# A change to a kernel

A Trainium2 kernel in raw Bass. Each change is traced through the code before it is run; then its result is given, and at the end why.

## The inputs

From the reference program:

~~~python
kernel_name = 'mk_conv_seq_d4_conv_nhwc768_r4_d43897'
~~~

The reference program's inputs, by name, type and shape:

~~~text
x: float32 [4, 16, 16, 192]
L0_conv_norm1_scale: float32 [192]
L0_conv_norm1_bias: float32 [192]
L0_conv_qkv_w: float32 [192, 576]
L0_conv_qkv_b: float32 [576]
L0_conv_rel_pos_h: float32 [27, 16]
L0_conv_rel_pos_w: float32 [27, 16]
L0_conv_proj_w: float32 [192, 192]
L0_conv_proj_b: float32 [192]
L0_conv_norm2_scale: float32 [192]
L0_conv_norm2_bias: float32 [192]
L0_conv_fc1_w: float32 [192, 768]
L0_conv_fc1_b: float32 [768]
L0_conv_fc2_w: float32 [768, 192]
L0_conv_fc2_b: float32 [192]
L1_conv_w1: float32 [8, 24, 24, 2]
L1_conv_b1: float32 [8, 24, 2]
L1_conv_w2: float32 [8, 24, 24, 2]
L1_conv_b2: float32 [8, 24, 2]
L2_conv_ln1_w: float32 [192]
L2_conv_ln1_b: float32 [192]
L2_conv_qkv_w: float32 [192, 576]
L2_conv_qkv_b: float32 [576]
L2_conv_proj_w: float32 [192, 192]
L2_conv_proj_b: float32 [192]
L2_conv_rel_pos_h: float32 [27, 16]
L2_conv_rel_pos_w: float32 [27, 16]
L2_conv_ln2_w: float32 [192]
L2_conv_ln2_b: float32 [192]
L2_conv_fc1_w: float32 [192, 768]
L2_conv_fc1_b: float32 [768]
L2_conv_fc2_w: float32 [768, 192]
L2_conv_fc2_b: float32 [192]
L3_conv_w1: float32 [2, 8, 24, 24]
L3_conv_b1: float32 [2, 8, 24]
L3_conv_w2: float32 [2, 8, 24, 24]
L3_conv_b2: float32 [2, 8, 24]
~~~

## The kernel

This version passes the check below. Parts that the changes do not touch are left out, as marked.

~~~python
from contextlib import ExitStack
import numpy as np
import concourse.bass as bass
from concourse import mybir
F32 = mybir.dt.float32
ALU = mybir.AluOpType
ACT = mybir.ActivationFunctionType
AX = mybir.AxisListType.X
IMAGES, SIDE, CH = 4, 16, 192
WIN = 14
EDGE = SIDE - WIN
PLACES = SIDE * SIDE
TOKENS = IMAGES * PLACES
TILES = TOKENS // 128
HALF = CH // 2
HEADS, HD = 12, 16
QUADS = HEADS // 4
GROUP = HALF // HD
HID = 4 * CH
HID_TILES = HID // 128
CODES = 2 * IMAGES
BIAS_ROW = 4 * HD
CODE_ROW = BIAS_ROW + 2 * WIN
AUG = CODE_ROW + CODES
PAD_RIGHT = WIN * (WIN - EDGE)
PAD_LOW = PAD_RIGHT + EDGE * (WIN - EDGE)
KEYS = TOKENS + PAD_RIGHT + PAD_LOW
HW_ROWS = WIN // 2
HALF_WIN = HW_ROWS * WIN
MAIN = IMAGES * WIN * WIN
RIGHT = IMAGES * WIN * EDGE
LOW = IMAGES * EDGE * SIDE
BIG = 1e30
HALF_COLS = SIDE // 2 + 1
MODES = SIDE * HALF_COLS
MCHUNK = MODES // 2
LAMBDA = 0.01
EPS = (1e-6, 1e-5)
def _places():
    h, w = np.divmod(np.arange(PLACES), SIDE)
    return h, w
# ... lines 42 to 62 left out
def _query_codes():
    out = np.zeros((CODES, TOKENS), np.float32)
    for b in range(IMAGES):
        out[b, MAIN + b * WIN * EDGE:MAIN + (b + 1) * WIN * EDGE] = 1.0
        for r in range(EDGE):
            at = MAIN + RIGHT + (EDGE * b + r) * SIDE
            out[b, at:at + WIN] = 1.0
            out[IMAGES + b, at + WIN:at + SIDE] = 1.0
    return out
# ... lines 72 to 99 left out
PROJ = []
# ... lines 101 to 103 left out
PROJ += [("v", 0, 0, "act"), ("v", 1, 0, "dve"), ("v", 2, 0, "act"), ("v", 3, 0, "dve"), ("v", 4, 0, "dve")]
def taken_out(j):
    who = PROJ[j][3]
    return who, sum(p[3] == who for p in PROJ[:j + 1])
def job(kind, group, part):
    return [p[:3] for p in PROJ].index((kind, group, part))
UNITS = [(IMAGES + s, 4 * q + n) for q in range(QUADS) for s in range(2) for n in range(4)]
UNITS += [(b, h) for b in range(IMAGES) for h in range(HEADS)]
N_UNITS = len(UNITS)
S_RING = 4
TURN_RING = 3
P_RING = 4
T_RING = 7
TURN_LAG = 3
PV_LAG = 6
def o_job(u):
    b, h = UNITS[u]
    return (0 if b >= IMAGES else b + 1) * QUADS + h // 4
LAST = [max(u // 4 for u in range(N_UNITS) if o_job(u) == j) for j in range((IMAGES + 1) * QUADS)]
def turned_by(u):
    return ("dve", (u + 3) // 3) if u % 3 == 0 else ("act", u - u // 3)
class Named:
    pass
def build(nc, t, out):
    ctx = ExitStack()
    with ctx:
        def sb(name, shape):
            return ctx.enter_context(nc.sbuf_tensor(name, shape, F32))
        def sem(name):
            return ctx.enter_context(nc.semaphore(name))
        m = Named()
        m.bank = [ctx.enter_context(nc.psum_tensor(f"bank{i}", [128, 512], F32)) for i in range(8)]
        m.qaug = sb("qaug", [128, HEADS, TOKENS])
# ... lines 137 to 142 left out
        m.qW = m.norm_q[0:HALF, :].rearrange("p (a n) -> p a n", a=2)
# ... lines 144 to 152 left out
        m.qb4 = sb("qb4", [HALF, 2, 2])
# ... lines 154 to 156 left out
        def carve(base, at, rows, *dims):
            n = int(np.prod(dims))
            view = base[0:rows, at:at + n]
            names = "abcde"[:len(dims)]
            if len(dims) > 1:
                view = view.rearrange(f"p ({' '.join(names)}) -> p {' '.join(names)}",
                                      **{k: d for k, d in zip(names, dims)})
            return view, at + n
        m.qT, at = carve(arena, 0, HALF, 2, TOKENS)
        m.kT, at = carve(arena, at, HALF, 2, KEYS)
        m.relhT, at = carve(arena, at, GROUP * WIN, 2, TOKENS)
        m.relwT, at = carve(arena, at, GROUP * WIN, 2, TOKENS)
        m.oT, at = carve(arena, 0, 128, QUADS, TOKENS)
        m.hidT, _ = carve(arena, at, 128, HID_TILES, TOKENS)
        m.xf, at = carve(arena, 0, HALF, 2, 2, IMAGES * MODES)
# ... lines 172 to 179 left out
        m.ak, at = carve(arena, at, HALF, 2, IMAGES * MODES)
        qflat = m.qaug[:, :, :].rearrange("p a b -> p (a b)")
        m.o1n, at = carve(qflat, 0, HALF, 2, 2, IMAGES * MODES)
        m.o2k, at = carve(qflat, at, HALF, 2, IMAGES * MODES)
# ... lines 184 to 192 left out
        ATT = ("vecs", "qkv", "rel", "cols", "rows", "proj", "fc1", "fc2")
# ... lines 194 to 203 left out
        f3.b = sb("f3_b", [HALF, 2, 2, 2])
        x_loaded = [sem(f"x_loaded{b}") for b in range(IMAGES)]
        ident_loaded = sem("ident_loaded")
        aug_rows_loaded = sem("aug_rows_loaded")
        spectral_loaded = sem("spectral_loaded")
        spare_set = sem("spare_set")
        v_zeroed, q_zeroed = sem("v_zeroed"), sem("q_zeroed")
        o1_ones_set = sem("o1_ones_set")
        space_back_loaded = sem("space_back_loaded")
        weights_mixed = sem("weights_mixed")
        stored = sem("stored")
        def stage(name, takers="act dve"):
            s = Named()
            s.pe = sem(f"{name}_pe")
            s.act = sem(f"{name}_act") if "act" in takers else None
            s.dve = sem(f"{name}_dve") if "dve" in takers else None
            return s
        def attention_sems(l):
            s = Named()
            s.loaded = {n: sem(f"{n}{l}_loaded") for n in ("vecs", "qkv", "rel", "late")}
            s.proj_in, s.out_proj = stage(f"proj_in{l}"), stage(f"out_proj{l}", "dve")
            s.fc1, s.fc2 = stage(f"fc1{l}", "act"), stage(f"fc2{l}", "dve")
            s.ln = []
            for k in range(2):
                n = stage(f"ln{l}_{k}")
                n.stats, n.mean, n.var, n.std, n.rstd, n.done = (sem(f"ln{l}_{k}_{q}") for q in ("stats", "mean", "var", "std", "rstd", "done"))
                s.ln.append(n)
            s.qb_scaled, s.kpad_set, s.bias_added = sem(f"qb_scaled{l}"), sem(f"kpad_set{l}"), sem(f"bias_added{l}")
            s.q_ordered, s.y_ordered = sem(f"q_ordered{l}"), sem(f"y_ordered{l}")
            s.aug = [sem(f"aug{l}_{q}") for q in range(QUADS)]
            s.scores, s.max, s.probs = sem(f"scores{l}"), sem(f"max{l}"), sem(f"probs{l}")
            s.recip, s.normed, s.pv, s.oT_out = sem(f"recip{l}"), sem(f"normed{l}"), sem(f"pv{l}"), sem(f"oT_out{l}")
            s.turn = stage(f"turn{l}")
            return s
        A = [attention_sems(0), attention_sems(1)]
        S1 = Named()
        S1.fwd, S1.mlp1 = stage("s1_fwd"), stage("s1_mlp1")
        S1.mlp2, S1.inv = stage("s1_mlp2", "dve"), stage("s1_inv", "dve")
        S1.clipped = sem("s1_clipped")
        S3 = Named()
        S3.fwd, S3.flip, S3.chan, S3.mlp1 = stage("s3_fwd"), stage("s3_flip"), stage("s3_chan"), stage("s3_mlp1")
        S3.o2k, S3.o2nk = stage("s3_o2k", "act"), stage("s3_o2nk", "dve")
        S3.back, S3.inv = stage("s3_back"), stage("s3_inv", "dve")
        S3.mixed, S3.ef, S3.s, S3.clipped = sem("s3_mixed"), sem("s3_ef"), sem("s3_s"), sem("s3_clipped")
        S3.shrunk, S3.hef, S3.hs = sem("s3_shrunk"), sem("s3_hef"), sem("s3_hs")
        def raster(ap):
            return ap.rearrange("k (b r w) -> k b r w", b=IMAGES, r=SIDE)
        def main(ap):
            return ap[:, 0:MAIN].rearrange("k (b r w) -> k b r w", b=IMAGES, r=WIN)
        def right(ap):
            return ap[:, MAIN:MAIN + RIGHT].rearrange("k (b r w) -> k b r w", b=IMAGES, r=WIN)
        def low(ap):
            return ap[:, MAIN + RIGHT:TOKENS].rearrange("k (b r w) -> k b r w", b=IMAGES, r=EDGE)
        def to_window_order(copy, dst, src, lo, hi):
            top = min(hi, WIN)
            copy(main(dst)[:, :, lo:top], src[:, :, 0:top - lo, 0:WIN])
            last = copy(right(dst)[:, :, lo:top], src[:, :, 0:top - lo, WIN:SIDE])
            return copy(low(dst), src[:, :, top - lo:hi - lo, :]) if hi > WIN else last
        def to_window_columns(copy, dst, src, lo, hi):
            left = min(hi, WIN)
            copy(main(dst)[:, :, :, lo:left], src[:, :, 0:WIN, 0:left - lo])
            if hi > WIN:
                copy(right(dst), src[:, :, 0:WIN, left - lo:hi - lo])
            return copy(low(dst)[:, :, :, lo:hi], src[:, :, WIN:SIDE, :])
        def window(ap, s):
            return raster(ap)[:, :, 0:WIN, WIN:SIDE] if s == 0 else raster(ap)[:, :, WIN:SIDE, :]
        EDGE_TOKENS = (RIGHT, LOW)
        EDGE_AT = (MAIN, MAIN + RIGHT)
        EDGE_PADS = ((TOKENS, PAD_RIGHT), (TOKENS + PAD_RIGHT, PAD_LOW))
        def turned_size(u):
            b = UNITS[u][0]
            return (HALF_WIN, 4 * HALF_WIN) if b < IMAGES else (EDGE_TOKENS[b - IMAGES], EDGE_TOKENS[b - IMAGES])
        def wait_for(eng, st, who, n):
            eng.wait_ge(st.act if who == "act" else st.dve, n)
        KEY_PIECES = (((0, 0, 3), (1, 4, 5)), ((1, 6, 7), (2, 8, 11)))
        AUG_LANDED = [16 * (3 * 4 + sum(p[0] == quad for g in KEY_PIECES for p in g)) for quad in range(QUADS)]
        block = ctx.enter_context(nc.Block())
        @block.sync
        def _(sp):
            x_dram = t["x"].rearrange("b h w c -> b (h w) c").rearrange("b (t p) c -> b p t c", p=128)
            for b in range(IMAGES):
                sp.dma_start(m.x[:, b], x_dram[b]).then_inc(x_loaded[b], 16)
            sp.dma_start(c["ident"][:, :], t["ident"]).then_inc(ident_loaded, 16)
            def load(l, name, s):
                sp.dma_start(w[l][name][:], t[f"{name}{l}"]).then_inc(s, 16)
            for name in ("vecs", "qkv", "rel"):
                load(0, name, A[0].loaded[name])
            sp.dma_start(m.kaug[BIAS_ROW:AUG], t["key_rows"].unsqueeze(1).broadcast_to([AUG - BIAS_ROW, QUADS, KEYS]))\
              .then_inc(aug_rows_loaded, 16)
            sp.dma_start(m.qaug[CODE_ROW:AUG], t["query_codes"].unsqueeze(1).broadcast_to([CODES, HEADS, TOKENS]))\
              .then_inc(aug_rows_loaded, 16)
            sp.wait_ge(q_zeroed, 1)
            for name in ("rows", "cols", "proj", "fc1", "fc2"):
                load(0, name, A[0].loaded["late"])
            sp.dma_start(f1.w1[:, 0:2], t["f1_w1"]).then_inc(spectral_loaded, 16)
            sp.dma_start(f1.w2[:, 0:2], t["f1_w2"]).then_inc(spectral_loaded, 16)
            sp.dma_start(f1.b1[:], t["f1_b1"]).then_inc(spectral_loaded, 16)
            sp.dma_start(f3.w[:], t["f3_w"]).then_inc(spectral_loaded, 16)
            sp.dma_start(f3.b[:], t["f3_b"]).then_inc(spectral_loaded, 16)
            for name in ("space_fwd", "flip", "inverse", "chan_fwd", "chan_back"):
                sp.dma_start(c[name][:], t[name]).then_inc(spectral_loaded, 16)
            load(1, "vecs", A[1].loaded["vecs"])
            load(1, "rel", A[1].loaded["rel"])
            load(1, "cols", A[1].loaded["late"])
            for l in range(2):
                s = A[l]
                if l == 1:
                    sp.wait_ge(A[0].proj_in.pe, len(PROJ))
                    load(1, "qkv", s.loaded["qkv"])
                    sp.wait_ge(A[0].out_proj.pe, IMAGES)
                    load(1, "proj", s.loaded["late"])
                    sp.wait_ge(A[0].bias_added, 2 * IMAGES)
                    load(1, "rows", s.loaded["late"])
                    sp.wait_ge(A[0].fc1.pe, 2 * HID_TILES)
                    load(1, "fc1", s.loaded["late"])
                    sp.wait_ge(A[0].fc2.pe, IMAGES)
                    load(1, "fc2", s.loaded["late"])
                for g in range(2):
                    for kind in ("q", "k", "rel_h", "rel_w"):
                        if kind == "q":
                            sp.wait_ge(s.q_ordered, g + 1)
                        else:
                            wait_for(sp, s.proj_in, *taken_out(job(kind, g, 1)))
                        if kind == "k":
                            sp.wait_ge(s.kpad_set, g + 1)
                            for quad, first, last in KEY_PIECES[g]:
                                sp.dma_start(m.kaug[HD * (first % 4):HD * (last % 4 + 1), quad, :],
                                             m.kT[HD * (first % GROUP):HD * (last % GROUP + 1), g]).then_inc(s.aug[quad], 16)
                            continue
                        for n in range(GROUP):
                            head = GROUP * g + n
                            if kind == "q":
                                lo = HD * (head % 4)
                                sp.dma_start(m.qaug[lo:lo + HD, head, :], m.qW[HD * n:HD * (n + 1), g]).then_inc(s.aug[head // 4], 16)
                            else:
                                lo, src = (BIAS_ROW, m.relhT) if kind == "rel_h" else (BIAS_ROW + WIN, m.relwT)
                                sp.dma_start(m.qaug[lo:lo + WIN, head, :], src[n:GROUP * WIN:GROUP, g]).then_inc(s.aug[head // 4], 16)
                if l == 1:
                    sp.wait_ge(S1.inv.pe, IMAGES)
                    sp.dma_start(c["space_back"][:], t["space_back"]).then_inc(space_back_loaded, 16)
            out_dram = out.rearrange("b h w c -> b (h w) c").rearrange("b (t p) c -> b p t c", p=128)
            for b in range(IMAGES):
                sp.wait_ge(S3.inv.dve, b + 1)
                sp.dma_start(out_dram[b], m.xb[:, b]).then_inc(stored, 16)
            sp.wait_ge(stored, 16 * IMAGES)
        @block.gpsimd
        def _(pool):
            pool.memset(m.qaug[0:BIAS_ROW], 0.0).then_inc(q_zeroed, 1)
            pool.memset(m.v[:], 0.0).then_inc(v_zeroed, 1)
            def attention(l, x_ready):
                s = A[l]
                pool.wait_ge(s.loaded["vecs"], 16)
                for g in range(2):
                    if l == 1 and g == 0:
                        pool.wait_ge(S1.inv.pe, IMAGES)
                        pool.wait_ge(S1.inv.dve, IMAGES)
                    pool.tensor_copy(m.kT[:, g, TOKENS:KEYS], w[l]["vecs"][:, 6 + g:7 + g].broadcast_to([HALF, KEYS - TOKENS]))\
                        .then_inc(s.kpad_set, 1)
                pool.wait_ge(s.ln[0].act, 2)
                pool.wait_ge(s.ln[0].dve, 2)
                for half in range(2):
                    to_window_order(pool.tensor_copy, m.yW[:, half], raster(m.yT[:, half]), 0, SIDE).then_inc(s.y_ordered, 1)
                for g in range(2):
                    wait_for(pool, s.proj_in, *taken_out(job("q", g, 1)))
                    to_window_order(pool.tensor_copy, m.qW[:, g], raster(m.qT[:, g]), 0, SIDE).then_inc(s.q_ordered, 1)
                pool.wait_ge(s.loaded["late"], 16 * 5)
                for b in range(IMAGES):
                    x_ready(pool, b)
                    pool.tensor_tensor(m.xb[:, b], m.x[:, b], w[l]["rows"][:, 0:1].broadcast_to([128, 2, CH]), ALU.add)\
                        .then_inc(s.bias_added, 1)
                for u in range(N_UNITS):
                    n, cols = turned_size(u)
                    pool.wait_ge(s.recip, u + 1)
                    p, by = m.probs[0:n, u % P_RING, 0:cols], m.recip[0:n, u % P_RING]
                    if UNITS[u][0] < IMAGES:
                        p = p.rearrange("k (a n) -> k a n", a=2)
                        pool.tensor_tensor(p, p, by.unsqueeze(2).broadcast_to([n, 2, cols // 2]), ALU.mult).then_inc(s.normed, 1)
                    else:
                        pool.tensor_scalar(p, p, by[:, 0:1], None, ALU.mult).then_inc(s.normed, 1)
                for b in range(IMAGES):
                    pool.wait_ge(s.out_proj.dve, b + 1)
                    pool.tensor_tensor(m.xb[:, b], m.x[:, b], w[l]["rows"][:, 1:2].broadcast_to([128, 2, CH]), ALU.add)\
                        .then_inc(s.bias_added, 1)
            attention(0, lambda eng, b: eng.wait_ge(x_loaded[b], 16))
            pool.wait_ge(spectral_loaded, 16 * 10)
            pool.tensor_scalar(f1.w1[:, 2], f1.w1[:, 1], -1.0, None, ALU.mult).then_inc(weights_mixed, 1)
            pool.tensor_scalar(f1.w2[0:HALF, 2], f1.w2[0:HALF, 1], -1.0, None, ALU.mult).then_inc(weights_mixed, 1)
            pool.tensor_tensor(f3.mixw[:, :, 0], f3.w[:, :, 0], f3.w[:, :, 1], ALU.add).then_inc(weights_mixed, 1)
            pool.tensor_tensor(f3.mixw[:, :, 1], f3.w[:, :, 0], f3.w[:, :, 1], ALU.subtract).then_inc(weights_mixed, 1)
            pool.wait_ge(weights_mixed, 4)
            pool.tensor_scalar(f3.mixw[:], f3.mixw[:], 0.5, None, ALU.mult).then_inc(weights_mixed, 1)
            attention(1, lambda eng, b: eng.wait_ge(S1.inv.dve, b + 1))
        @block.tensor
        def _(pe):
            mm = nc.tensor.matmul
            def turn_norm(ln, bank0, g):
                for i in range(4):
                    pe.wait_ge(ln.done, 4 * g + i + 1)
                    for half in range(2):
                        last = nc.tensor.transpose(m.bank[bank0 + 2 * g + half][0:HALF, 128 * i:128 * (i + 1)],
                                                   m.xn[:, 4 * g + i, HALF * half:HALF * (half + 1)], c["ident"][:])
                        if i == 3:
                            last.then_inc(ln.pe, 1)
            def out_project(s, wl, b):
                pe.wait_ge(s.oT_out, QUADS * (b + 2))
                for tile in range(2):
                    for quad in range(QUADS):
                        at = PLACES * b + 128 * tile
                        last = mm(m.bank[b][:, CH * tile:CH * (tile + 1)], m.oT[:, quad, at:at + 128], wl["proj"][:, quad],
                                  start=quad == 0, stop=quad == QUADS - 1)
                last.then_inc(s.out_proj.pe, 1)
            def attention(l):
# ... lines 416 to 420 left out
                pe.wait_ge(s.loaded["rel"], 16)
                for j, (kind, g, part, _) in enumerate(PROJ):
                    if j >= 4:
                        wait_for(pe, s.proj_in, *taken_out(j - 4))
                    if j == 2:
                        turn_norm(s.ln[0], 0, 1)
# ... lines 427 to 429 left out
                    bank = m.bank[4 + j % 4]
                    if kind in "qk":
                        col = (0 if kind == "q" else CH) + HALF * g
                        for half in range(2):
                            last = mm(bank[0:HALF, :], wl["qkv"][:, half, col:col + HALF], m.yT[:, half, 512 * part:512 * (part + 1)],
                                      start=half == 0, stop=half == 1)
                    elif kind in ("rel_h", "rel_w"):
                        wait_for(pe, s.proj_in, *taken_out(job("q", g, 1)))
                        q = raster(m.qT[:, g])
                        for n in range(SIDE // 2):
                            at = SIDE // 2 * part + n
                            table = wl["rel"][:, 0 if kind == "rel_h" else 1, GROUP * (WIN - 1 - at % WIN):GROUP * (2 * WIN - 1 - at % WIN)]
                            last = mm(bank[0:GROUP * WIN, 64 * n:64 * (n + 1)], table, q[:, :, at, :] if kind == "rel_h" else q[:, :, :, at],
                                      start=True, stop=True)
                    else:
                        pe.wait_ge(s.y_ordered, 2)
                        for tile in range(2):
                            n = HALF_WIN if g < IMAGES else EDGE_TOKENS[tile]
                            at = HALF_WIN * (2 * g + tile) if g < IMAGES else EDGE_AT[tile]
                            for half in range(2):
                                last = mm(bank[0:n, CH * tile:CH * (tile + 1)], m.yW[:, half, at:at + n], wl["qkv"][:, half, 2 * CH:3 * CH],
                                          start=half == 0, stop=half == 1)
                    last.then_inc(s.proj_in.pe, 1)
                if l == 0:
                    pe.wait_ge(aug_rows_loaded, 16 * 2)
                for step in range(N_UNITS + PV_LAG):
                    if step < N_UNITS:
                        b, h = UNITS[step]
                        if step >= S_RING:
                            pe.wait_ge(s.probs, step - S_RING + 1)
                        if b == IMAGES and h % 4 == 0:
                            pe.wait_ge(s.aug[h // 4], AUG_LANDED[h // 4])
                        q, k = m.qaug[0:AUG, h], m.kaug[:, h // 4, 0:TOKENS]
                        bank = m.bank[step % S_RING]
                        if b < IMAGES:
                            keys = raster(k)[:, b, 0:WIN, 0:WIN]
                            for part in range(2):
                                at = HALF_WIN * (2 * b + part)
                                last = mm(bank[0:HALF_WIN, 2 * HALF_WIN * part:2 * HALF_WIN * (part + 1)], q[:, at:at + HALF_WIN], keys,
                                          start=True, stop=True)
                        else:
                            e = b - IMAGES
                            n, (pad_at, pads) = EDGE_TOKENS[e], EDGE_PADS[e]
                            asking = q[:, EDGE_AT[e]:EDGE_AT[e] + n]
                            mm(bank[0:n, 0:n], asking, window(k, e), start=True, stop=True)
                            last = mm(bank[0:n, n:n + pads], asking, m.kaug[:, h // 4, pad_at:pad_at + pads], start=True, stop=True)
                        last.then_inc(s.scores, 1)
                    if TURN_LAG <= step < N_UNITS + TURN_LAG:
                        u = step - TURN_LAG
                        b, h = UNITS[u]
                        if u == 0:
                            pe.wait_ge(s.proj_in.act, taken_out(job("v", 2, 0))[1])
                            pe.wait_ge(s.proj_in.dve, taken_out(job("v", 4, 0))[1])
                        pe.wait_ge(s.normed, u + 1)
                        if u >= TURN_RING:
                            wait_for(pe, s.turn, *turned_by(u - TURN_RING))
                        bank = m.bank[S_RING + u % TURN_RING]
                        if b < IMAGES:
                            for key in range(2):
                                for part in range(2):
                                    at = HALF_WIN * (2 * key + part)
                                    src = m.probs[0:HALF_WIN, u % P_RING, HALF_WIN * (2 * part + key):HALF_WIN * (2 * part + key + 1)]
                                    last = nc.tensor.transpose(bank[0:HALF_WIN, at:at + HALF_WIN], src, c["ident"][0:HALF_WIN, 0:HALF_WIN])
                        else:
                            n = EDGE_TOKENS[b - IMAGES]
# ... lines 495 to 586 left out
            def spectral3():
# ... lines 588 to 612 left out
                for j in range(8):
# ... lines 614 to 618 left out
                    o = m.bank[j % 4][0:HALF, 0:2 * MODES]
                    lo = slice(HALF * half, HALF * (half + 1))
                    mm(o, f3.mixw[:, 0, nk, lo], m.ak[:, half, cols], start=True, stop=False)
                    last = mm(o, f3.mixw[:, 0, 1 - nk, lo], m.an[:, half, cols], start=False, stop=True)
                    last.then_inc(S3.mlp1.pe, 1)
                for j in range(4):
                    half, g = divmod(j, 2)
                    pe.wait_ge(S3.mlp1.act, j + 1)
                    pe.wait_ge(S3.mlp1.dve, j + 1)
                    cols = slice(2 * MODES * g, 2 * MODES * (g + 1))
                    lo = slice(HALF * half, HALF * (half + 1))
                    o = m.bank[4 + j][0:HALF, 0:2 * MODES]
                    mm(o, f3.mixw[:, 1, 0, lo], m.o1n[0:HALF, half, 0, cols], start=True, stop=False)
                    last = mm(o, f3.mixw[:, 1, 1, lo], m.o1n[0:HALF, half, 1, cols], start=False, stop=True)
                    last.then_inc(S3.o2k.pe, 1)
                for j in range(4):
                    half, g = divmod(j, 2)
                    cols = slice(2 * MODES * g, 2 * MODES * (g + 1))
                    lo = slice(HALF * half, HALF * (half + 1))
                    o = m.bank[j][0:HALF, 0:2 * MODES]
                    mm(o, f3.mixw[:, 1, 0, lo], m.o1n[0:HALF, half, 1, cols], start=True, stop=False)
                    pe.wait_ge(S3.o2k.act, j + 1)
                    last = mm(o, f3.mixw[:, 1, 1, lo], m.o2k[:, half, cols], start=False, stop=True)
                    last.then_inc(S3.o2nk.pe, 1)
                for chunk in range(2):
# ... lines 644 to 666 left out
        def _(act):
            run = nc.scalar.activation
            def load_table(func):
                run(m.spare[:, 0:1], m.spare[:, 1:2], func)
            def root(ln, g):
                act.wait_ge(ln.var, g + 1)
                run(m.std[:, 4 * g:4 * g + 4], m.var[:, 4 * g:4 * g + 4], ACT.Sqrt).then_inc(ln.std, 1)
            def take_norm(wl, ln, bank0, col, g):
                act.wait_ge(ln.pe, 2 * g + 1)
                run(m.yT[:, 0, 512 * g:512 * (g + 1)], m.bank[bank0 + 2 * g][0:HALF, :], ACT.Identity,
                    scale=wl["vecs"][:, col:col + 1], bias=wl["vecs"][:, col + 2:col + 3]).then_inc(ln.act, 1)
            def attention(l):
                s, wl = A[l], w[l]
                load_table(ACT.Sqrt)
                for g in range(2):
                    root(s.ln[0], g)
                    act.wait_ge(s.loaded["vecs"], 16)
                    take_norm(wl, s.ln[0], 0, 0, g)
                act.wait_ge(s.qb_scaled, 1)
                act.wait_ge(s.loaded["late"], 16 * 5)
                for j, (kind, g, part, who) in enumerate(PROJ):
                    if who != "act":
                        continue
                    act.wait_ge(s.proj_in.pe, j + 1)
                    bank = m.bank[4 + j % 4]
                    if kind == "q":
                        ins = run(m.qT[:, g, 512 * part:512 * (part + 1)], bank[0:HALF, :], ACT.Identity, scale=HD ** -0.5,
                                  bias=m.qb4[:, l, g:g + 1])
                    elif kind == "rel_h":
                        ins = to_window_order(lambda dst, src: run(dst, src, ACT.Copy), m.relhT[:, g],
                                              bank[0:GROUP * WIN, :].rearrange("k (r b w) -> k b r w", r=8, b=IMAGES), 8 * part, 8 * part + 8)
                    else:
                        if l == 0 and g == 0:
                            act.wait_ge(v_zeroed, 1)
                        ins = run(m.v[0:HALF_WIN, 2 * g:2 * g + 2, :, 0:HD],
                                  bank[0:HALF_WIN, 0:2 * CH].rearrange("k (t h c) -> k t h c", t=2, c=HD), ACT.Copy)
                    ins.then_inc(s.proj_in.act, 1)
                load_table(ACT.Exp)
                for step in range(N_UNITS + PV_LAG + 1):
                    if step < N_UNITS:
                        b, h = UNITS[step]
                        act.wait_ge(s.max, step + 1)
                        if step >= P_RING:
                            act.wait_ge(s.turn.pe, step - P_RING + 1)
                        bank, slot = m.bank[step % S_RING], step % P_RING
                        if b < IMAGES:
                            for part in range(2):
                                cols = slice(2 * HALF_WIN * part, 2 * HALF_WIN * (part + 1))
                                ins = run(m.probs[0:HALF_WIN, slot, cols], bank[0:HALF_WIN, cols], ACT.Exp,
                                          bias=m.negmax[0:HALF_WIN, slot, part:part + 1], accum_out=m.sums[0:HALF_WIN, slot, part:part + 1])
                        else:
                            e = b - IMAGES
                            n, keys = EDGE_TOKENS[e], EDGE_TOKENS[e] + EDGE_PADS[e][1]
                            ins = run(m.probs[0:n, slot, 0:keys], bank[0:n, 0:keys], ACT.Exp, bias=m.negmax[0:n, slot, 0:1],
                                      accum_out=m.sums[0:n, slot, 0:1])
                        ins.then_inc(s.probs, 1)
                    if TURN_LAG <= step < N_UNITS + TURN_LAG and turned_by(step - TURN_LAG)[0] == "act":
                        u = step - TURN_LAG
                        act.wait_ge(s.turn.pe, u + 1)
                        if u >= T_RING:
                            act.wait_ge(s.pv, (u - T_RING) // 4 + 1)
                        n, cols = turned_size(u)
                        run(m.probsT[0:n, u % T_RING, 0:cols], m.bank[S_RING + u % TURN_RING][0:n, 0:cols], ACT.Copy).then_inc(s.turn.act, 1)
                    for j, burst in enumerate(LAST):
                        if step == 4 * burst + 3 + PV_LAG + 1:
                            act.wait_ge(s.pv, burst + 1)
                            bank, o = m.bank[7], m.oT[:, j % QUADS]
                            bias = wl["cols"][:, HID_TILES + j % QUADS:HID_TILES + j % QUADS + 1]
                            if j == 0:
                                act.wait_ge(s.aug[QUADS - 1], AUG_LANDED[QUADS - 1])
                            if j >= QUADS:
                                ins = run(raster(o)[:, j // QUADS - 1, 0:WIN, 0:WIN], bank[:, 0:2 * HALF_WIN].rearrange("k (r w) -> k r w", r=WIN),
                                          ACT.Identity, bias=bias)
                            else:
                                run(window(o, 0), bank[:, 0:RIGHT].rearrange("k (b r w) -> k b r w", b=IMAGES, r=WIN), ACT.Identity, bias=bias)
                                ins = run(window(o, 1), bank[:, RIGHT:RIGHT + LOW].rearrange("k (b r w) -> k b r w", b=IMAGES, r=EDGE),
                                          ACT.Identity, bias=bias)
                            ins.then_inc(s.oT_out, 1)
                load_table(ACT.Sqrt)
                root(s.ln[1], 0)
                take_norm(wl, s.ln[1], 4, 10, 0)
                root(s.ln[1], 1)
                load_table(ACT.Gelu)
                for j in range(2 * HID_TILES):
                    g, hid = divmod(j, HID_TILES)
                    if j == 2:
                        take_norm(wl, s.ln[1], 4, 10, 1)
                    act.wait_ge(s.fc1.pe, j + 1)
                    run(m.hidT[:, hid, 512 * g:512 * (g + 1)], m.bank[j % 4][:, :], ACT.Gelu, bias=wl["cols"][:, hid:hid + 1])\
                        .then_inc(s.fc1.act, 1)
            def spectral1():
                for j in range(0, 8, 2):
                    b, half = divmod(j, 2)
                    act.wait_ge(S1.fwd.pe, j + 1)
                    run(m.xf[:, half, :, MODES * b:MODES * (b + 1)], m.bank[j % 4][0:HALF, 0:2 * MODES].rearrange("k (a n) -> k a n", a=2),
                        ACT.Copy, scale=1.0 / SIDE).then_inc(S1.fwd.act, 1)
                for j in range(0, 8, 2):
                    g, half = j // 4, j // 2 % 2
                    act.wait_ge(S1.mlp1.pe, j + 1)
                    run(m.o1[0:HALF, half, 0, 2 * MODES * g:2 * MODES * (g + 1)], m.bank[4 + j % 4][0:HALF, 0:2 * MODES], ACT.Relu,
                        bias=f1.b1[:, 0, half:half + 1]).then_inc(S1.mlp1.act, 1)
            def spectral3():
                for b in range(0, IMAGES, 2):
                    act.wait_ge(S3.flip.pe, b + 1)
                    run(m.an[:, :, MODES * b:MODES * (b + 1)], m.bank[4 + b][0:HALF, 0:2 * MODES].rearrange("k (a n) -> k a n", a=2), ACT.Copy)\
                        .then_inc(S3.flip.act, 1)
                for j in range(8):
                    mix, half = (3, 2, 0, 1)[j % 4], j // 4
                    if mix == 2:
                        continue
                    act.wait_ge(S3.fwd.pe, j + 1)
                    if mix == 3:
                        dst = m.hpart[0:HALF, half, 0:2 * MODES]
                        run(dst, m.bank[j % 4][0:HALF, 0:2 * MODES], ACT.Copy).then_inc(S3.fwd.act, 1)
                    else:
                        run(m.z[:, half, :, 2 * mix], m.bank[j % 4][0:HALF, 0:2 * MODES].rearrange("k (a n) -> k a n", a=2), ACT.Copy)\
                            .then_inc(S3.fwd.act, 1)
                for j in (0, 2):
                    act.wait_ge(S3.chan.pe, j + 1)
                    run(m.ak[:, j // 2, 0:2 * MODES], m.bank[4 + j][0:HALF, 0:2 * MODES], ACT.Copy).then_inc(S3.chan.act, 1)
                for j in range(0, 8, 2):
                    half, g = j // 4, j // 2 % 2
                    act.wait_ge(S3.mlp1.pe, j + 1)
                    run(m.o1n[0:HALF, half, 0, 2 * MODES * g:2 * MODES * (g + 1)], m.bank[j % 4][0:HALF, 0:2 * MODES], ACT.Relu,
                        bias=f3.b[:, 0, 0, half:half + 1]).then_inc(S3.mlp1.act, 1)
                for j in range(4):
                    half, g = divmod(j, 2)
                    act.wait_ge(S3.o2k.pe, j + 1)
                    run(m.o2k[:, half, 2 * MODES * g:2 * MODES * (g + 1)], m.bank[4 + j][0:HALF, 0:2 * MODES], ACT.Identity,
                        bias=f3.b[:, 1, 0, half:half + 1]).then_inc(S3.o2k.act, 1)
                for j in range(8):
                    chunk, mix = j // 4, (3, 2, 0, 1)[j % 4]
                    if mix == 2:
                        continue
                    act.wait_ge(S3.back.pe, j + 1)
                    bank = m.bank[4 + j % 4][0:MCHUNK, 0:2 * CH]
                    if mix == 3:
                        run(m.hpart[0:MCHUNK, chunk, :], bank, ACT.Copy).then_inc(S3.back.act, 1)
                    else:
                        run(m.gb[:, :, chunk, 2 * mix], bank.rearrange("k (a n) -> k a n", a=2), ACT.Copy).then_inc(S3.back.act, 1)
            act.wait_ge(spare_set, 1)
            attention(0)
# ... lines 809 to 812 left out
        def _(dve):
            def normalise(wl, ln, x_ready, eps, bank0, col):
                def take_norm(g):
                    dve.wait_ge(ln.pe, 2 * g + 2)
                    dve.tensor_scalar(m.yT[:, 1, 512 * g:512 * (g + 1)], m.bank[bank0 + 2 * g + 1][0:HALF, :],
                                      wl["vecs"][:, col + 1:col + 2], wl["vecs"][:, col + 3:col + 4], ALU.mult, ALU.add).then_inc(ln.dve, 1)
# ... lines 819 to 837 left out
            def attention(l, x_ready):
                s, wl = A[l], w[l]
                def first_input(b):
                    x_ready(b)
                    if b == 2:
                        dve.wait_ge(s.loaded["vecs"], 16)
                        dve.tensor_scalar(m.qb4[:, l], wl["vecs"][:, 4:6], HD ** -0.5, None, ALU.mult).then_inc(s.qb_scaled, 1)
                def add_output(b):
                    dve.wait_ge(s.out_proj.pe, b + 1)
                    dve.wait_ge(s.bias_added, b + 1)
                    dve.tensor_tensor(m.x[:, b], m.bank[b][:, 0:2 * CH].rearrange("k (t c) -> k t c", t=2), m.xb[:, b], ALU.add)\
                       .then_inc(s.out_proj.dve, 1)
                    dve.wait_ge(s.out_proj.dve, b + 1)
                normalise(wl, s.ln[0], first_input, EPS[l], 0, 0)
                for j, (kind, g, part, who) in enumerate(PROJ):
                    if who != "dve":
                        continue
                    dve.wait_ge(s.proj_in.pe, j + 1)
                    bank = m.bank[4 + j % 4]
                    if kind == "k":
# ... lines 858 to 866 left out
                    else:
                        for e in range(2):
                            n = EDGE_TOKENS[e]
                            ins = dve.tensor_copy(m.v[0:n, 2 * IMAGES + e, :, 0:HD],
                                                  bank[0:n, CH * e:CH * (e + 1)].rearrange("k (h c) -> k h c", c=HD))
                    ins.then_inc(s.proj_in.dve, 1)
                for step in range(N_UNITS + TURN_LAG):
                    if step < N_UNITS:
# ... lines 875 to 880 left out
                        else:
                            n, keys = EDGE_TOKENS[b - IMAGES], EDGE_TOKENS[b - IMAGES] + EDGE_PADS[b - IMAGES][1]
                            ins = dve.tensor_reduce(m.negmax[0:n, slot, 0:1], bank[0:n, 0:keys], AX, ALU.max, negate=True)
                        ins.then_inc(s.max, 1)
                    if 1 <= step < N_UNITS + 1:
                        u = step - 1
# ... lines 887 to 902 left out
            def spectral1():
                dve.memset(m.o1[HALF:HALF + 1, :, 0], 1.0).then_inc(o1_ones_set, 1)
                for j in range(1, 8, 2):
                    b, half = divmod(j, 2)
                    dve.wait_ge(S1.fwd.pe, j + 1)
                    dve.tensor_scalar(m.xf[:, half, :, MODES * b:MODES * (b + 1)],
                                      m.bank[j % 4][0:HALF, 0:2 * MODES].rearrange("k (a n) -> k a n", a=2),
                                      1.0 / SIDE, None, ALU.mult).then_inc(S1.fwd.dve, 1)
                for j in range(1, 8, 2):
                    g, half = j // 4, j // 2 % 2
# ... lines 913 to 923 left out
            def add_inverse(b):
                dve.wait_ge(S1.inv.pe, b + 1)
                dve.tensor_tensor(m.x[:, b], m.bank[4 + b][:, 0:2 * CH].rearrange("k (t c) -> k t c", t=2), m.x[:, b], ALU.add)\
                   .then_inc(S1.inv.dve, 1)
                dve.wait_ge(S1.inv.dve, b + 1)
            def unmix(dst, g, h, stage_sem):
                dve.tensor_tensor(dst(0, 1), g[0], h[1], ALU.add)
                dve.tensor_tensor(dst(1, 1), g[1], h[0], ALU.subtract)
                dve.tensor_tensor(dst(0, 3), g[0], h[1], ALU.subtract)
                dve.tensor_tensor(dst(1, 3), g[1], h[0], ALU.add).then_inc(stage_sem, 1)
            def spectral3():
                dve.wait_ge(A[1].fc2.dve, IMAGES)
# ... lines 936 to 989 left out
def _halves(v):
    return v.reshape(2, HALF).T
def _block_diagonal(blocks):
    n = blocks.shape[-1]
    out = np.zeros((HALF, 2, HALF), blocks.dtype)
    for i in range(8):
        lo = n * (i % 4)
        out[lo:lo + n, i // 4, lo:lo + n] = blocks[i]
    return out
# ... lines 999 to 1036 left out
def kernel(**inputs):
# ... lines 1038 to 1043 left out
    for name, a in laid.items():
        a = np.ascontiguousarray(a)
        arrays[f"in_{name}"] = a
        args[name] = nc.dram_tensor(f"in_{name}", a.shape, mybir.dt.from_np(a.dtype), kind="ExternalInput").ap()
    out = nc.dram_tensor("out", (IMAGES, SIDE, SIDE, CH), F32, kind="ExternalOutput").ap()
# ... lines 1049 to 1052 left out
~~~

## The check

Each version is built for the chip and then run in the instruction-level simulator with its race detector on. The run must end, and the outputs must be finite and agree with the reference within bounds. A version can fail by a data race, a semaphore race, a deadlock, NaN or inf, wrong values, a read of memory that it has not written, or a refusal by the build. The simulator fills memory that was never written with NaN and refuses most reads of bytes that still belong to an earlier tile.

## Change 1, to the kernel above

~~~diff
--- before.py
+++ after.py
@@ -229,7 +229,8 @@
                 n.stats, n.mean, n.var, n.std, n.rstd, n.done = (sem(f"ln{l}_{k}_{q}") for q in ("stats", "mean", "var", "std", "rstd", "done"))
                 s.ln.append(n)
             s.qb_scaled, s.kpad_set, s.bias_added = sem(f"qb_scaled{l}"), sem(f"kpad_set{l}"), sem(f"bias_added{l}")
-            s.q_ordered, s.y_ordered = sem(f"q_ordered{l}"), sem(f"y_ordered{l}")
+            s.y_ordered = sem(f"y_ordered{l}")
+            s.aug_bias = [sem(f"aug_bias{l}_{g}") for g in range(2)]
             s.aug = [sem(f"aug{l}_{q}") for q in range(QUADS)]
             s.scores, s.max, s.probs = sem(f"scores{l}"), sem(f"max{l}"), sem(f"probs{l}")
             s.recip, s.normed, s.pv, s.oT_out = sem(f"recip{l}"), sem(f"normed{l}"), sem(f"pv{l}"), sem(f"oT_out{l}")
@@ -276,7 +277,7 @@
         def wait_for(eng, st, who, n):
             eng.wait_ge(st.act if who == "act" else st.dve, n)
         KEY_PIECES = (((0, 0, 3), (1, 4, 5)), ((1, 6, 7), (2, 8, 11)))
-        AUG_LANDED = [16 * (3 * 4 + sum(p[0] == quad for g in KEY_PIECES for p in g)) for quad in range(QUADS)]
+        AUG_LANDED = [16 * (4 + sum(p[0] == quad for g in KEY_PIECES for p in g)) for quad in range(QUADS)]
         block = ctx.enter_context(nc.Block())
         @block.sync
         def _(sp):
@@ -320,24 +321,22 @@
                     load(1, "fc2", s.loaded["late"])
                 for g in range(2):
                     for kind in ("q", "k", "rel_h", "rel_w"):
-                        if kind == "q":
-                            sp.wait_ge(s.q_ordered, g + 1)
-                        else:
-                            wait_for(sp, s.proj_in, *taken_out(job(kind, g, 1)))
+                        wait_for(sp, s.proj_in, *taken_out(job(kind, g, 1)))
                         if kind == "k":
                             sp.wait_ge(s.kpad_set, g + 1)
                             for quad, first, last in KEY_PIECES[g]:
                                 sp.dma_start(m.kaug[HD * (first % 4):HD * (last % 4 + 1), quad, :],
                                              m.kT[HD * (first % GROUP):HD * (last % GROUP + 1), g]).then_inc(s.aug[quad], 16)
                             continue
-                        for n in range(GROUP):
-                            head = GROUP * g + n
-                            if kind == "q":
+                        if kind == "q":
+                            for n in range(GROUP):
+                                head = GROUP * g + n
                                 lo = HD * (head % 4)
                                 sp.dma_start(m.qaug[lo:lo + HD, head, :], m.qW[HD * n:HD * (n + 1), g]).then_inc(s.aug[head // 4], 16)
-                            else:
-                                lo, src = (BIAS_ROW, m.relhT) if kind == "rel_h" else (BIAS_ROW + WIN, m.relwT)
-                                sp.dma_start(m.qaug[lo:lo + WIN, head, :], src[n:GROUP * WIN:GROUP, g]).then_inc(s.aug[head // 4], 16)
+                            continue
+                        lo, src = (BIAS_ROW, m.relhT) if kind == "rel_h" else (BIAS_ROW + WIN, m.relwT)
+                        sp.dma_start(m.qaug[lo:lo + WIN, GROUP * g:GROUP * (g + 1), :],
+                                     src[:, g]).then_inc(s.aug_bias[g], 16)
                 if l == 1:
                     sp.wait_ge(S1.inv.pe, IMAGES)
                     sp.dma_start(c["space_back"][:], t["space_back"]).then_inc(space_back_loaded, 16)
@@ -363,9 +362,6 @@
                 pool.wait_ge(s.ln[0].dve, 2)
                 for half in range(2):
                     to_window_order(pool.tensor_copy, m.yW[:, half], raster(m.yT[:, half]), 0, SIDE).then_inc(s.y_ordered, 1)
-                for g in range(2):
-                    wait_for(pool, s.proj_in, *taken_out(job("q", g, 1)))
-                    to_window_order(pool.tensor_copy, m.qW[:, g], raster(m.qT[:, g]), 0, SIDE).then_inc(s.q_ordered, 1)
                 pool.wait_ge(s.loaded["late"], 16 * 5)
                 for b in range(IMAGES):
                     x_ready(pool, b)
@@ -459,6 +455,7 @@
                             pe.wait_ge(s.probs, step - S_RING + 1)
                         if b == IMAGES and h % 4 == 0:
                             pe.wait_ge(s.aug[h // 4], AUG_LANDED[h // 4])
+                            pe.wait_ge(s.aug_bias[0 if h == 0 else 1], 16 * 2)
                         q, k = m.qaug[0:AUG, h], m.kaug[:, h // 4, 0:TOKENS]
                         bank = m.bank[step % S_RING]
                         if b < IMAGES:
@@ -690,8 +687,13 @@
                     act.wait_ge(s.proj_in.pe, j + 1)
                     bank = m.bank[4 + j % 4]
                     if kind == "q":
-                        ins = run(m.qT[:, g, 512 * part:512 * (part + 1)], bank[0:HALF, :], ACT.Identity, scale=HD ** -0.5,
-                                  bias=m.qb4[:, l, g:g + 1])
+                        def scaled(dst, src):
+                            return run(dst, src, ACT.Identity, scale=HD ** -0.5, bias=m.qb4[:, l, g:g + 1])
+                        scaled(m.qT[:, g, 512 * part:512 * (part + 1)], bank[0:HALF, :])
+                        two, src = slice(2 * part, 2 * part + 2), bank[0:HALF, :].rearrange("k (b r w) -> k b r w", b=2, r=SIDE)
+                        scaled(main(m.qW[:, g])[:, two], src[:, :, 0:WIN, 0:WIN])
+                        scaled(right(m.qW[:, g])[:, two], src[:, :, 0:WIN, WIN:SIDE])
+                        ins = scaled(low(m.qW[:, g])[:, two], src[:, :, WIN:SIDE, :])
                     elif kind == "rel_h":
                         ins = to_window_order(lambda dst, src: run(dst, src, ACT.Copy), m.relhT[:, g],
                                               bank[0:GROUP * WIN, :].rearrange("k (r b w) -> k b r w", r=8, b=IMAGES), 8 * part, 8 * part + 8)
@@ -733,6 +735,7 @@
                             bank, o = m.bank[7], m.oT[:, j % QUADS]
                             bias = wl["cols"][:, HID_TILES + j % QUADS:HID_TILES + j % QUADS + 1]
                             if j == 0:
+                                act.wait_ge(s.aug_bias[1], 16 * 2)
                                 act.wait_ge(s.aug[QUADS - 1], AUG_LANDED[QUADS - 1])
                             if j >= QUADS:
                                 ins = run(raster(o)[:, j // QUADS - 1, 0:WIN, 0:WIN], bank[:, 0:2 * HALF_WIN].rearrange("k (r w) -> k r w", r=WIN),
~~~

### Trace

1. The diff in order.
- Semaphores: `q_ordered` goes, and `aug_bias[0..1]` comes in for each layer.
- `AUG_LANDED`: the factor 3*4 becomes 4.
- SP: q now waits on `proj_in` instead of `q_ordered`. The q DMAs stay one per head on `aug[quad]`. Six rel DMAs per kind and group become one, into `m.qaug[lo:lo+WIN, 6g:6g+6, :]` from `src[:, g]`, on `aug_bias[g]`.
- Pool: the copies from qT to qW and their waits go.
- PE: a wait on `aug_bias` is added at each quad's first unit.
- ACT: each q job now writes qT plus three pieces of qW from the bank. A wait on `aug_bias[1]` precedes the first oT write.

2. Counts on `aug`. Each quad has four heads, hence four q DMAs. Key pieces are quad 0: one, quad 1: two, quad 2: one. The totals are 80, 96 and 80, and `AUG_LANDED` gives 16*(4+1), 16*(4+2), 16*(4+1). All waits are for the full total, so shared DMA increments are harmless. The Trainium skill's DMA page warns that only the full increment means the data has landed, and the full sum satisfies that.

3. Counts on `aug_bias`. Each group issues rel_h and rel_w, 32 in all, and every wait is `16 * 2`. UNITS begins with b=4, heads 0..3, then b=5, heads 0..3, then b=4, head 4 at step 8, and b=4, head 8 at step 16. At h=0 PE waits for group 0 (heads 0..5). At h=4 it waits for group 1 (heads 6..11), and heads 4 and 5 were covered at step 0. Head 8 repeats the group 1 wait. Every bias row is landed before `q = m.qaug[0:AUG, h]` is read, including rows for the later image units.

4. Does the merged DMA put the same rows in the same heads? Old: head 6g+n, bias row i received `src[n:84:6]`, row i, which is partition 6i+n. New: the destination walks i in 0..13, n in 0..5, then 1024 tokens; the source walks partitions 0..83, then 1024 tokens. Element (i, n) is the (6i+n)-th row: i=0,n=0 is 0; i=7,n=3 is 45; i=13,n=5 is 83. Equal. Both have 86016 elements.

5. Is that DMA legal? Destination dim 0 steps partitions 64..77 (or 78..91), and later dims stay inside a row of `qaug`. The source has partitions in dim 0 only. So the rule about partition steps in later dims is kept. The slowest dims are 14 and 84, so k is 14; each engine takes one destination partition and six source partitions, the same stretch of the stream. The shapes differ, [14,6,1024] against [84,1024]. No printed line shows the builder refusing it; some uncertainty remains.

6. ACT pieces for part 0: `two` is 0:2, and src is [96,2,16,16]. Main is [96,2,14,14] on both sides, right [96,2,14,2], low [96,2,2,16]. For part 1, `two` is 2:4, and the bank holds tokens 512..1023, images 2 and 3. MAIN+RIGHT+LOW is 784+112+128=1024, so all of qW is filled before SP reads it. Scale and bias are the same as for qT, so the values match the former copies. Inputs are fp32 PSUM, outputs fp32 SBUF, four dims as in the passing relh copies.

7. Completion: only `low` carries the increment. ScalarE is a strict FIFO, and all four instructions are on it, with the increment on an engine instruction. SP waits on `taken_out(job("q", g, 1))`, the ACT count through q part 1. PE refills bank 4+j%4 after `taken_out(j - 4)`, which is that same last increment; the three extra bank reads precede it.

8. The earlier write of qW is the serious question. It lives in `norm_q`, whose name suggests that `xn` shares it; lines 137 to 142 are left out. Formerly Pool wrote qW after q part 1. Now ACT writes after q part 0, perhaps job 0, while PE calls `turn_norm(s.ln[0], 0, 1)` at j == 2. Could a transpose of xn still be reading?

9. Before its projection loop ACT runs take_norm for g=0 and g=1, the latter waiting for `ln.pe` 3. That value comes from i=3, half 0, of the second group. Matmuls complete in program order, so tiles 0..6 and half 0 of tile 7 are read. Only half 1 of tile 7 may be pending. If xn begins at column 0, that is 7*192+96=1440 to 1535. q group 0 writes columns 0..1023, disjoint. q group 1, part 0 would write 1024..1415, 1808..1863 and 1920..1983, also disjoint. Any part 1 job needs the second half of yT, so it must come at j≥2, and its `proj_in.pe` wait follows the whole turn. The overlap closes under the likely layout; the exact alias and job order are unseen.

10. Next writer of that memory: ln[1] of the same layer. PE has waited for all three `aug` totals by step 16, so the qW DMA reads have landed before out_proj, which DVE awaits before normalising again.

11. oT over qT and kT in the arena. qT takes columns 0..2047, kT 2048..4815, and oT 0..3071. The first ACT write is at step 4*1+3+7=14. It waits for pv 2, issued after PE's step-8 waits on `aug[1]` and `aug_bias[1]`, and directly for `aug[2]`. `aug[0]` and `aug_bias[0]` were met at step 0. All DMA reads of kT, relhT and relwT are finished. Pool no longer reads qT; PE's rel matmuls finished before the scores.

12. Removed Pool waits: two on `proj_in` for q. Pool's next work is xb, which waits for late weights and `x_ready`, and then the probs scaling, which waits for `recip`. In layer 1, x_ready needs `S1.inv.dve`. Neither reads qT. Whether xb shares bytes with something is in lines left out. No printed line still uses `q_ordered`.

13. Deadlock? SP waits for q group 0 on ACT. ACT needs `qb_scaled`, late weights and `proj_in.pe`. In layer 0 SP loads the late weights before these waits, and in layer 1 likewise. PE's projection jobs wait for none of the aug DMAs. In layer 1 SP writes qaug only after layer 1's q jobs, long after layer 0's scores. The chain moves.

14. Weighing: counts, element order, ring reuse and arena ordering agree. The riskiest new access is ACT's early write to qW, closed by `act.wait_ge(ln.pe, 2 * g + 1)` with g=1 and the disjoint columns. Left over are the hidden alias and the builder's treatment of unequal DMA shapes. The forecast is a pass.

Verdict before the run: it passes the check (chance of passing: 83 in 100).

### Result

The version passed the check.

## Why change 1 passed

A near version failed with a semaphore race:

~~~text
SemaphoreRace: PE (I-685) waits for semaphore $149 aug_bias0 >= 32, which can be met by SP (I-93) (incremented it to 16), SP (I-95) (incremented it to 32) and also by SP (I-108) (incremented it to 48), SP (I-110) (incremented it to 64): on hardware the wait may pass after either.
~~~

From that version to this one:

~~~diff
--- before.py
+++ after.py
@@ -231,5 +231,5 @@
             s.qb_scaled, s.kpad_set, s.bias_added = sem(f"qb_scaled{l}"), sem(f"kpad_set{l}"), sem(f"bias_added{l}")
             s.y_ordered = sem(f"y_ordered{l}")
-            s.aug_bias = sem(f"aug_bias{l}")
+            s.aug_bias = [sem(f"aug_bias{l}_{g}") for g in range(2)]
             s.aug = [sem(f"aug{l}_{q}") for q in range(QUADS)]
             s.scores, s.max, s.probs = sem(f"scores{l}"), sem(f"max{l}"), sem(f"probs{l}")
@@ -337,5 +337,5 @@
                         lo, src = (BIAS_ROW, m.relhT) if kind == "rel_h" else (BIAS_ROW + WIN, m.relwT)
                         sp.dma_start(m.qaug[lo:lo + WIN, GROUP * g:GROUP * (g + 1), :],
-                                     src[:, g]).then_inc(s.aug_bias, 16)
+                                     src[:, g]).then_inc(s.aug_bias[g], 16)
                 if l == 1:
                     sp.wait_ge(S1.inv.pe, IMAGES)
@@ -456,5 +456,5 @@
                         if b == IMAGES and h % 4 == 0:
                             pe.wait_ge(s.aug[h // 4], AUG_LANDED[h // 4])
-                            pe.wait_ge(s.aug_bias, 16 * 2 * (1 if h // 4 == 0 else 2))
+                            pe.wait_ge(s.aug_bias[0 if h == 0 else 1], 16 * 2)
                         q, k = m.qaug[0:AUG, h], m.kaug[:, h // 4, 0:TOKENS]
                         bank = m.bank[step % S_RING]
@@ -736,5 +736,5 @@
                             bias = wl["cols"][:, HID_TILES + j % QUADS:HID_TILES + j % QUADS + 1]
                             if j == 0:
-                                act.wait_ge(s.aug_bias, 16 * 4)
+                                act.wait_ge(s.aug_bias[1], 16 * 2)
                                 act.wait_ge(s.aug[QUADS - 1], AUG_LANDED[QUADS - 1])
                             if j >= QUADS:
~~~

It could most easily have broken at PE's first wait for the bias rows. Heads 0 to 5 come from group 0's rel_h and rel_w DMAs, heads 6 to 11 from group 1's, and nothing makes SP wait for group 0's DMAs to land before it issues group 1's.

The near version counted all four on one `aug_bias0`, total 64, and let PE pass the first quad at 32. The message says that 32 "can be met by" SP (I-93) and SP (I-95), "and also by" SP (I-108) and SP (I-110). The last two are likely group 1's DMAs, since they take the count to 48 and 64. PE could then read `m.qaug[0:AUG, h]` before group 0's rows had landed.

Here `s.aug_bias = [sem(f"aug_bias{l}_{g}") for g in range(2)]` with `.then_inc(s.aug_bias[g], 16)` gives each semaphore two DMAs. `pe.wait_ge(s.aug_bias[0 if h == 0 else 1], 16 * 2)` therefore asks for a full total that only that group can supply. The message states the rule; the Trainium skill's DMA page gives the hardware reason: DMAs run on engines that finish independently, and an intermediate count does not tell which bytes have landed.

Whether the near version reads stale rows on a chip was not run.

The trace in hindsight. Step 3 decided it: two DMAs per group make 32, every wait asks for 32, and head 4's quad is covered by both groups' waits. Step 2 applied the full-total rule to `aug`: 80, 96 and 80 recount correctly.

Step 14 named ACT's early qW write as the riskiest access; the near run shows that the shared bias count was a real trap, which step 3 had closed without contrasting it with one shared semaphore.

Step 5's doubt about unequal DMA shapes is settled for build and simulator. Steps 8 and 9 rested on left-out lines for the `norm_q` alias and the job order; the pass shows no reported race there but does not confirm the assumed layout. The chip was not run.

To carry over. When per-head DMAs are merged and their semaphore is regrouped, check that each wait asks for the full total of the DMAs on that semaphore, or that the DMAs it does not count are ordered after the wait or after the DMAs it counts; where a consumer needs only the first group, a threshold partway through a shared count can otherwise be met by the later group's DMAs.
